# Start offset of the per-panel follow-up work in the five-product graph kernel

A Trainium2 kernel in raw Bass, reviewed for correctness before it was run.

## The reference

~~~python
import numpy as np
import jax
import jax.numpy as jnp
def _softmax(x, axis=-1):
    return jax.nn.softmax(x, axis=axis)
def _gelu(x):
    return jax.nn.gelu(x, approximate=True)
def _silu(x):
    return jax.nn.silu(x)
def _sigmoid(x):
    return jax.nn.sigmoid(x)
def _layernorm(x, axis=-1, eps=1e-05):
    m = jnp.mean(x, axis=axis, keepdims=True)
    v = jnp.var(x, axis=axis, keepdims=True)
    return (x - m) / jnp.sqrt(v + eps)
def _scatter_add(tgt, idx, src, axis=0):
    return tgt.at[idx].add(src)
def _segment_sum(src, seg, n):
    return jax.ops.segment_sum(src, seg, n)
kernel_name = 'mk_adj_preln_d2_adj_r2_030b0f'
def setup_inputs(seed: int=0):
    np.random.seed(seed)
    _w = jnp.asarray
    def _rec_inputs():
        import jax
        import jax.numpy as jnp
        _gk = jax.random.key(seed)
        x = -0.0005207 + 1.001 * jax.random.normal(jax.random.fold_in(_gk, 1), (4096, 128), jnp.float32)
        _a = jax.random.bernoulli(jax.random.fold_in(_gk, 2), 0.000488281, (4096, 4096))
        _a = jnp.logical_or(_a, jnp.swapaxes(_a, -1, -2))
        _a = jnp.logical_or(_a, jnp.eye(4096, dtype=bool))
        _af = _a.astype(jnp.float32)
        _af = _af * jax.random.uniform(jax.random.fold_in(_gk, 3), (4096, 4096), jnp.float32, 0.05, 1)
        adj = _af
        return (x, adj)
    x, adj = _rec_inputs()
    def _L0_gnn_setup():
        import jax, jax.numpy as jnp
        import numpy as np
        IN_DIM = 128
        OUT_DIM = 128
        N = 8192
        key = jax.random.key(seed)
        k_x, k_adj, k_w, k_b = jax.random.split(key, 4)
        x = jax.random.normal(k_x, (N, IN_DIM), dtype=jnp.float32)
        adj = jax.random.uniform(k_adj, (N, N), dtype=jnp.float32)
        bound = 1.0 / np.sqrt(2 * IN_DIM)
        W = jax.random.uniform(k_w, (OUT_DIM, 2 * IN_DIM), dtype=jnp.float32, minval=-bound, maxval=bound)
        b = jax.random.uniform(k_b, (OUT_DIM,), dtype=jnp.float32, minval=-bound, maxval=bound)
        return {'x': x, 'adj': adj, 'W': W, 'b': b}
    _L0_gnn_all = _L0_gnn_setup()
    _L0_gnn_in = {k: v for k, v in _L0_gnn_all.items() if k in ('W', 'b')}
    del _L0_gnn_all
    def _L1_gnn_setup():
        import jax, jax.numpy as jnp
        import numpy as np
        N, D_IN, D_HID, D_OUT, K = (5000, 128, 128, 128, 3)
        def cheb_conv(x, L, W, b):
            Tx0 = x
            out = Tx0 @ W[0]
            Tx1 = L @ x
            out = out + Tx1 @ W[1]
            for k in range(2, W.shape[0]):
                Tx2 = 2.0 * (L @ Tx1) - Tx0
                out = out + Tx2 @ W[k]
                Tx0, Tx1 = (Tx1, Tx2)
            return out + b
        key = jax.random.key(seed)
        ks = jax.random.split(key, 4)
        x = jax.random.normal(ks[0], (N, D_IN), dtype=jnp.float32)
        L = jax.random.normal(ks[1], (N, N), dtype=jnp.float32) / jnp.sqrt(jnp.float32(N))
        W0 = jax.random.normal(ks[2], (K, D_IN, D_HID), dtype=jnp.float32) / jnp.sqrt(jnp.float32(D_IN))
        b0 = jnp.zeros((D_HID,), dtype=jnp.float32)
        W1 = jax.random.normal(ks[3], (K, D_HID, D_OUT), dtype=jnp.float32) / jnp.sqrt(jnp.float32(D_HID))
        b1 = jnp.zeros((D_OUT,), dtype=jnp.float32)
        return {'x': x, 'L': L, 'W0': W0, 'b0': b0, 'W1': W1, 'b1': b1}
    _L1_gnn_all = _L1_gnn_setup()
    _L1_gnn_in = {k: v for k, v in _L1_gnn_all.items() if k in ('W0', 'b0', 'W1', 'b1')}
    del _L1_gnn_all
    return {'x': x, 'adj': adj, 'L0_gnn_W': _L0_gnn_in['W'], 'L0_gnn_b': _L0_gnn_in['b'], 'L1_gnn_W0': _L1_gnn_in['W0'], 'L1_gnn_b0': _L1_gnn_in['b0'], 'L1_gnn_W1': _L1_gnn_in['W1'], 'L1_gnn_b1': _L1_gnn_in['b1']}
def reference(x, adj, L0_gnn_W, L0_gnn_b, L1_gnn_W0, L1_gnn_b0, L1_gnn_W1, L1_gnn_b1):
    import jax
    import jax.numpy as jnp
    def _L0_gnn_ref(x, adj, W, b):
        import jax, jax.numpy as jnp
        import numpy as np
        IN_DIM = 128
        OUT_DIM = 128
        N = 8192
        h_N = jnp.matmul(adj, x)
        h_cat = jnp.concatenate([x, h_N], axis=-1)
        out = jnp.maximum(jnp.einsum('nd,od->no', h_cat, W) + b, 0.0)
        return out
    def _L1_gnn_ref(x, L, W0, b0, W1, b1):
        import jax, jax.numpy as jnp
        import numpy as np
        N, D_IN, D_HID, D_OUT, K = (5000, 128, 128, 128, 3)
        def cheb_conv(x, L, W, b):
            Tx0 = x
            out = Tx0 @ W[0]
            Tx1 = L @ x
            out = out + Tx1 @ W[1]
            for k in range(2, W.shape[0]):
                Tx2 = 2.0 * (L @ Tx1) - Tx0
                out = out + Tx2 @ W[k]
                Tx0, Tx1 = (Tx1, Tx2)
            return out + b
        h = jax.nn.elu(cheb_conv(x, L, W0, b0))
        h = jax.nn.elu(cheb_conv(h, L, W1, b1))
        return h
    h = jnp.maximum(_layernorm(x, axis=-1), 0.0)
    x = x + _L0_gnn_ref(h, adj, L0_gnn_W, L0_gnn_b)
    h = jnp.maximum(_layernorm(x, axis=-1), 0.0)
    x = x + _L1_gnn_ref(h, adj, L1_gnn_W0, L1_gnn_b0, L1_gnn_W1, L1_gnn_b1)
    return x
_drawn_inputs = setup_inputs
def setup_inputs(seed=0):
    import zlib
    import numpy as np
    out = dict(_drawn_inputs(seed))
    spreads = {'L1_gnn_b0': (0.0, 0.649), 'L1_gnn_b1': (0.0, 0.8)}
    factors = {}
    for name, (base, spread) in spreads.items():
        noise = np.random.default_rng([zlib.crc32(name.encode()), seed]).standard_normal(out[name].shape)
        drawn = base * np.exp(spread * noise) if base else spread * noise
        out[name] = jnp.asarray(drawn.astype(out[name].dtype))
    for name, factor in factors.items():
        out[name] = (out[name] * factor).astype(out[name].dtype)
    return out
~~~

## The kernel before

This version passed the check below.

~~~python
from contextlib import ExitStack
import concourse.bass as bass
from concourse import mybir
F32 = mybir.dt.float32
F32R = mybir.dt.float32r
ALU = mybir.AluOpType
ACT = mybir.ActivationFunctionType
P = 128
N = 4096
BLOCKS = N // P
PANEL = 1024
PANELS = N // PANEL
TILES = BLOCKS
KEPT = 15
KEPT_TILES = 2
LOADED = TILES - KEPT_TILES
GROUP = 512
GROUPS = N // GROUP
PAIRS = LOADED // 2
RAW_SLOTS = 5
SPLIT_SLOTS = 4
EPS = 1e-5
DIRECT_UNTIL = 28
DIRECT = (4,13,22)
LAG = 2
STAGGER = {"LN": 10, "MID": 12, "ELU": 12, "LAST": 12}
AFTER = ["LN", "MID", "ELU", "MID", "LAST"]
W_SELF, W_NEIGH = 0, 1
W_ZERO = {0: 2, 1: 5}
W_ONE = {0: 3, 1: 6}
W_TWO = {0: 4, 1: 7}
WEIGHTS = 8
def forward(product, first):
    return first if product == 0 else product % 2 == 1
def tile_at(product, first, i):
    return i if forward(product, first) else TILES - 1 - i
def panel_at(product, step):
    return step if product % 2 == 0 else (3 * step + 3) & 3
def half_at(product, g):
    return g if product % 2 == 0 else 1 - g
def slot_at(product, n, slots):
    return n % slots if product % 2 == 0 else slots - 1 - n % slots
def direct(product, first, i):
    return product == 0 and (i < DIRECT_UNTIL and i % 4 < 2 if first else i in DIRECT)
def loaded_number(i):
    return i if i < KEPT else i - KEPT_TILES
def place_of(q):
    return q if q < KEPT else q + KEPT_TILES
def pair_place(product, panel, g, again=0):
    if product < 0:
        return 2 * panel + g
    if product == 0:
        return GROUPS + 4 * panel + 2 * again + g
    return 3 * GROUPS + GROUPS * (product - 1) + 2 * panel + g
def build(nc, x, adj_pairs, adj_kept, w0t, w1, w2, b0, b1, b2, out):
    with ExitStack() as ctx:
        def sb(name, shape, dt=F32):
            return ctx.enter_context(nc.sbuf_tensor(name, shape, dt))
        def sem(name):
            return ctx.enter_context(nc.semaphore(name))
        s_hi = [sb(f"s_hi{i}", [P, N], F32R) for i in range(2)]
        s_lo = [sb(f"s_lo{i}", [P, N], F32R) for i in range(2)]
        rest = sb("rest", [P, N])
        xres = sb("xres", [P, N])
        raw = sb("raw", [P, RAW_SLOTS, 2 * PANEL])
        kept = sb("kept", [P, PANELS * KEPT_TILES * PANEL])
        a_hi = sb("a_hi", [P, SPLIT_SLOTS, PANEL], F32R)
        a_lo = sb("a_lo", [P, SPLIT_SLOTS, PANEL], F32R)
        w_hi = sb("w_hi", [P, WEIGHTS, P], F32R)
        w_lo = sb("w_lo", [P, WEIGHTS, P], F32R)
        pair_hi = sb("pair_hi", [P, GROUP], F32R)
        pair_lo = sb("pair_lo", [P, GROUP], F32R)
        pre = sb("pre", [P, GROUP])
        expo = sb("expo", [P, GROUP])
        act_out = sb("act_out", [P, GROUP])
        opening = [act_out, pre]
        ident = sb("ident", [P, P])
        bias0 = sb("bias0", [P, P])
        bias_col = sb("bias_col", [P, 2])
        plain = sb("plain", [P, len(DIRECT) * P])
        eps = sb("eps", [P, 1])
        warm = sb("warm", [P, 1])
        stats = sb("stats", [P, BLOCKS, 6])
        meanvar = sb("meanvar", [P, BLOCKS, 2])
        std = sb("std", [P, BLOCKS])
        rstd = sb("rstd", [P, BLOCKS])
        shift = sb("shift", [P, BLOCKS])
        sums = ctx.enter_context(nc.psum_tensor("sums", [P, 2 * PANEL], F32))
        small_a = [ctx.enter_context(nc.psum_tensor(f"small_a{i}", [P, GROUP], F32)) for i in range(2)]
        small_b = [ctx.enter_context(nc.psum_tensor(f"small_b{i}", [P, GROUP], F32)) for i in range(2)]
        x_loaded = [sem(f"x_loaded{i}") for i in range(GROUPS)]
        w_loaded = sem("w_loaded")
        bias_loaded = sem("bias_loaded")
        raw_loaded = [sem(f"raw_loaded{i}") for i in range(RAW_SLOTS)]
        kept_loaded = sem("kept_loaded")
        zeros_ready = sem("zeros_ready")
        ident_ready = sem("ident_ready")
        eps_ready = sem("eps_ready")
        w_sub = sem("w_sub")
        w_made = sem("w_made")
        w_hi_ready = sem("w_hi_ready")
        w_lo_ready = sem("w_lo_ready")
        hi_ready = sem("hi_ready")
        lo_ready = sem("lo_ready")
        tile_used = sem("tile_used")
        pair_hi_ready = sem("pair_hi_ready")
        pair_lo_ready = sem("pair_lo_ready")
        pair_used = sem("pair_used")
        stat_hi_ready = sem("stat_hi_ready")
        stat_lo_ready = sem("stat_lo_ready")
        rest_ready = sem("rest_ready")
        plain_ready = sem("plain_ready")
        pre_ready = sem("pre_ready")
        res_ready = sem("res_ready")
        stats_ready = sem("stats_ready")
        meanvar_ready = sem("meanvar_ready")
        std_ready = sem("std_ready")
        rstd_ready = sem("rstd_ready")
        shift_ready = sem("shift_ready")
        neg_ready = sem("neg_ready")
        expo_ready = sem("expo_ready")
        norm_ready = sem("norm_ready")
        elu_ready = sem("elu_ready")
        turned = sem("turned")
        out_ready = sem("out_ready")
        stored = sem("stored")
        def used(product, step, i):
            return (product * PANELS + step) * TILES + i + 1
        def splits(product, step, i):
            if product == 0 and isinstance(step, int) and step == 0:
                return sum(not direct(0, True, n) for n in range(i + 1))
            if product:
                return (used(product, step, i) - SPLIT_SLOTS * product - DIRECT_UNTIL // 2
                        - (PANELS - 1) * len(DIRECT))
            return (TILES - len(DIRECT)) * step + (i + 1 - sum(n <= i for n in DIRECT)
                                                   - DIRECT_UNTIL // 2 + len(DIRECT))
        def splits_before(product):
            return splits(product - 1, PANELS - 1, TILES - 1)
        def loads(product, step, q):
            return (PAIRS // RAW_SLOTS * PANELS - 1) * product + PAIRS // RAW_SLOTS * step + q // RAW_SLOTS + 1
        def stat(product, k):
            return (product + 1) * GROUPS + k + 1
        rest_count = stat
        def norms(product, k):
            return (product + 1) * GROUPS + k + 1
        def elus(product, k):
            return 1 + (GROUPS if product == 4 else 0) + k + 1
        def residuals(k):
            return 1 + k + 1
        def turns(product, k):
            return {-1: 0, 0: 1, 2: 2, 4: 3}[product] * GROUPS + k + 1
        def cols(product, step, g):
            return bass.ds(panel_at(product, step) * PANEL + half_at(product, g) * GROUP, GROUP)
        def sum_cols(step, half):
            return bass.ds((step % 2) * PANEL + half * GROUP, GROUP)
        def blk(b):
            return slice(b * P, (b + 1) * P)
        def source(product, first, step, i):
            t = tile_at(product, first, i)
            if KEPT <= t < KEPT + KEPT_TILES:
                return kept[:, bass.ds((panel_at(product, step) * KEPT_TILES + t - KEPT) * PANEL, PANEL)]
            half = loaded_number(t) % 2
            return raw[:, slot_at(product, loaded_number(i) // 2, RAW_SLOTS), half * PANEL:(half + 1) * PANEL]
        def conv(product):
            return 0 if product < 3 else 1
        block = ctx.enter_context(nc.Block())
        @block.sync
        def _(sp):
            def load(product, first, step, q):
                if q >= RAW_SLOTS:
                    before = [place_of(2 * (q - RAW_SLOTS) + n) for n in range(2)]
                    if any(direct(product, first, i) for i in before):
                        sp.wait_ge(tile_used, used(product, step, before[1]))
                    elif product and first and before[1] < SPLIT_SLOTS:
                        sp.wait_ge(lo_ready, splits_before(product))
                    else:
                        sp.wait_ge(lo_ready, splits(product, step, before[1]))
                elif not first:
                    before = place_of(2 * (q + PAIRS - RAW_SLOTS) + 1)
                    if product == 0:
                        sp.wait_ge(tile_used, used(product, step - 1, before))
                    else:
                        sp.wait_ge(lo_ready, splits(product, step - 1, before))
                pair = q if forward(product, first) else PAIRS - 1 - q
                slot = slot_at(product, q, RAW_SLOTS)
                sp.dma_start(raw[:, slot, :], adj_pairs[bass.ds(panel_at(product, step) * PAIRS + pair, 1), :, :]
                             ).then_inc(raw_loaded[slot], 16)
            def load_kept(first, step):
                if not first:
                    sp.wait_ge(kept_loaded, 16 * step)
                sp.dma_start(kept[:, bass.ds(step * KEPT_TILES * PANEL, KEPT_TILES * PANEL)],
                             adj_kept[bass.ds(step, 1), :, :]).then_inc(kept_loaded, 16)
            def load_x(k):
                sp.dma_start(xres[:, k * GROUP:(k + 1) * GROUP],
                             x[:, k * GROUP:(k + 1) * GROUP]).then_inc(x_loaded[k], 16)
            def store(step):
                for g in range(2):
                    sp.wait_ge(out_ready, 2 * step + g + 1)
                    where = bass.ds(step * PANEL + g * GROUP, GROUP)
                    sp.dma_start(out[:, where], xres[:, where]).then_inc(stored, 16)
            def panel_loads(product, first, step):
                for q in range(RAW_SLOTS if product and first else 0, PAIRS):
                    load(product, first, step, q)
                    if product == 0 and first and q % 2 == 0 and q // 2 + 2 < GROUPS:
                        load_x(q // 2 + 2)
                    if product == 0 and q == KEPT // 2 - RAW_SLOTS:
                        load_kept(first, step)
                    if product == 4 and not first and q == PAIRS - 2:
                        store(step - 1)
            load_x(0)
            load_x(1)
            for product in range(5):
                panel_loads(product, True, 0)
                with sp.Fori(1, PANELS) as step:
                    panel_loads(product, False, step)
            store(PANELS - 1)
            sp.wait_ge(stored, 16 * GROUPS)
        @block.gpsimd
        def _(pool):
            nc.gpsimd.memset(eps[:], EPS).then_inc(eps_ready, 1)
            nc.gpsimd.memset(expo[:], 0.0).then_inc(elu_ready, 1)
            nc.gpsimd.memset(pre[:], 0.0).then_inc(res_ready, 1)
            nc.gpsimd.memset(ident[:], 0.0).then_inc(zeros_ready, 1)
            pool.wait_ge(zeros_ready, 1)
            nc.gpsimd.affine_select(out=ident[:], in_=ident[:], compare_op=ALU.not_equal, fill=1.0,
                                    base=0, pattern=[[-1, P]], channel_multiplier=1
                                    ).then_inc(ident_ready, 1)
        @block.scalar
        def _(act):
            def split_hi(product, first, step, i):
                if (product and first and i < SPLIT_SLOTS) or direct(product, first, i):
                    return
                t = tile_at(product, first, i)
                if KEPT <= t < KEPT + KEPT_TILES:
                    if product == 0:
                        act.wait_ge(kept_loaded, 16 * (step + 1))
                else:
                    q = loaded_number(i) // 2
                    if not (product and first and q < RAW_SLOTS):
                        act.wait_ge(raw_loaded[slot_at(product, q, RAW_SLOTS)], 16 * loads(product, step, q))
                if not (product == 0 and first and i < SPLIT_SLOTS):
                    act.wait_ge(tile_used, used(product, step, i - SPLIT_SLOTS))
                nc.scalar.activation(a_hi[:, slot_at(product, i, SPLIT_SLOTS), :], source(product, first, step, i),
                                     ACT.Copy).then_inc(hi_ready, 1)
            def sums_to_pair(product, step, g):
                act.wait_ge(tile_used, used(product, step, TILES - 1))
                act.wait_ge(pair_used, pair_place(product, step, g))
                nc.scalar.activation(pair_hi[:], sums[:, sum_cols(step, half_at(product, g))],
                                     ACT.Copy).then_inc(pair_hi_ready, 1)
            def norm_std(n, first):
                act.wait_ge(meanvar_ready, n)
                nc.scalar.activation(std[:, first:first + 4], meanvar[:, first:first + 4, 1], ACT.Sqrt,
                                     bias=eps[:]).then_inc(std_ready, 1)
            def norm_opening(k):
                act.wait_ge(shift_ready, k + 1)
                if k == 1:
                    act.wait_ge(res_ready, 1)
                if k >= 2:
                    act.wait_ge(turned, k - 1)
                    act.wait_ge(stat_lo_ready, k - 1)
                    act.wait_ge(tile_used, used(0, 0, 4 * (k - 2) + 1))
                for b in range(4):
                    last = nc.scalar.activation(opening[k % 2][:, blk(b)], xres[:, (4 * k + b) * P:(4 * k + b + 1) * P],
                                                ACT.Relu, bias=shift[:, 4 * k + b:4 * k + b + 1],
                                                scale=rstd[:, 4 * k + b:4 * k + b + 1])
                last.then_inc(norm_ready, 1)
                act.wait_ge(norm_ready, k + 1)
                nc.scalar.activation(s_hi[0][:, k * GROUP:(k + 1) * GROUP], opening[k % 2][:],
                                     ACT.Copy).then_inc(stat_hi_ready, 1)
                for n, i in enumerate(DIRECT):
                    t = tile_at(0, False, i)
                    if t // 4 == k:
                        nc.scalar.activation(plain[:, blk(n)], opening[k % 2][:, blk(t % 4)],
                                             ACT.Copy).then_inc(plain_ready, 1)
            def norm_apply(product, step, g, first):
                k = 2 * step + g
                act.wait_ge(shift_ready, norms(product, k))
                act.wait_ge(turned, norms(product, k - 1))
                act.wait_ge(stat_lo_ready, stat(product, k - 1))
                for b in range(4):
                    last = nc.scalar.activation(act_out[:, blk(b)],
                                                xres[:, bass.ds(step * PANEL + (4 * g + b) * P, P)], ACT.Relu,
                                                bias=shift[:, first + b:first + b + 1],
                                                scale=rstd[:, first + b:first + b + 1])
                last.then_inc(norm_ready, 1)
                act.wait_ge(norm_ready, norms(product, k))
                nc.scalar.activation(s_hi[(product + 1) % 2][:, cols(0, step, g)], act_out[:],
                                     ACT.Copy).then_inc(stat_hi_ready, 1)
            def turned_to_pair(product, step, g):
                act.wait_ge(turned, turns(product, 2 * step + g))
                act.wait_ge(pair_used, pair_place(product, step, g, 1))
                nc.scalar.activation(pair_hi[:], small_a[g][:], ACT.Copy).then_inc(pair_hi_ready, 1)
            def stat_high(product, step, g):
                nc.scalar.activation(s_hi[(product + 1) % 2][:, cols(product, step, g)], small_a[g][:],
                                     ACT.Copy).then_inc(stat_hi_ready, 1)
            def rest_from_product(product, step, g):
                act.wait_ge(pair_used, pair_place(product, step, g, 1) + 1)
                if product == 0:
                    act.wait_ge(bias_loaded, 48)
                c = 0 if product == 0 else 1
                nc.scalar.activation(rest[:, cols(product, step, g)], small_b[g][:], ACT.Identity,
                                     bias=bias_col[:, c:c + 1]).then_inc(rest_ready, 1)
            def after(product, step, i):
                kind = AFTER[product]
                for g in range(2):
                    k = 2 * step + g
                    s = i - LAG - STAGGER[AFTER[product]] * g
                    if kind in ("LN", "MID") and s == 0:
                        sums_to_pair(product, step, g)
                    if kind == "LN" and s == 9:
                        norm_std(norms(0, k), 4 * g)
                    if kind == "LN" and s == 12:
                        norm_apply(product, step, g, 4 * g)
                    if kind == "LN" and s == 15:
                        turned_to_pair(product, step, g)
                    if kind == "LN" and s == 19:
                        rest_from_product(product, step, g)
                    if kind == "MID" and s == 4:
                        act.wait_ge(pair_used, pair_place(product, step, g) + 1)
                        stat_high(product, step, g)
                    if kind in ("ELU", "LAST") and s == 1:
                        n = elus(product, k)
                        act.wait_ge(pre_ready, GROUPS + n - 1)
                        act.wait_ge(elu_ready, n - 1)
                        nc.scalar.activation(expo[:], pre[:], ACT.Relu, scale=-1.0).then_inc(neg_ready, 1)
                        act.wait_ge(neg_ready, n - 1)
                        nc.scalar.activation(expo[:], expo[:], ACT.Exp, scale=-1.0).then_inc(expo_ready, 1)
                    if kind == "ELU" and s == 6:
                        act.wait_ge(turned, turns(product, k))
                        stat_high(product, step, g)
                    if kind == "ELU" and s == 7:
                        act.wait_ge(pair_used, pair_place(product, step, g))
                        nc.scalar.activation(pair_hi[:], act_out[:], ACT.Copy).then_inc(pair_hi_ready, 1)
                    if kind == "ELU" and s == 12:
                        rest_from_product(product, step, g)
            act.dma_start(rest[:, 0:2 * P], w0t).then_inc(w_loaded, 16)
            act.dma_start(rest[:, 2 * P:5 * P], w1).then_inc(w_loaded, 16)
            act.dma_start(rest[:, 5 * P:8 * P], w2).then_inc(w_loaded, 16)
            act.dma_start(bias0[:], b0).then_inc(bias_loaded, 16)
            act.dma_start(bias_col[:, 0:1], b1).then_inc(bias_loaded, 16)
            act.dma_start(bias_col[:, 1:2], b2).then_inc(bias_loaded, 16)
            act.wait_ge(eps_ready, 1)
            nc.scalar.activation(warm[:], eps[:], ACT.Sqrt)
            norm_std(1, 0)
            norm_opening(0)
            norm_std(2, 4)
            for i in range(TILES):
                k, r = i // 4, i % 4
                split_hi(0, True, 0, i)
                if i == 0:
                    act.wait_ge(w_made, 1)
                    nc.scalar.activation(w_hi[:, :, :], rest[:, 0:WEIGHTS * P].rearrange("p (w n) -> p w n", n=P),
                                         ACT.Copy).then_inc(w_hi_ready, 1)
                if r == 1:
                    turned_to_pair(-1, k // 2, k % 2)
                if r == 2 and k + 1 < GROUPS:
                    norm_opening(k + 1)
                if r == 2 and k + 2 < GROUPS:
                    norm_std(k + 3, 4 * k + 8)
            for product in range(5):
                if product:
                    for i in range(TILES):
                        split_hi(product, True, 0, i)
                        after(product - 1, PANELS - 1, i)
                with act.Fori(1, PANELS) as step:
                    for i in range(TILES):
                        split_hi(product, False, step, i)
                        after(product, step - 1, i)
            for i in range(TILES):
                after(4, PANELS - 1, i)
        @block.vector
        def _(dve):
            def split_lo(product, first, step, i):
                if (product and first and i < SPLIT_SLOTS) or direct(product, first, i):
                    return
                dve.wait_ge(hi_ready, splits(product, step, i))
                slot = slot_at(product, i, SPLIT_SLOTS)
                nc.vector.tensor_tensor(a_lo[:, slot, :], source(product, first, step, i),
                                        a_hi[:, slot, :].bitcast(F32), ALU.subtract).then_inc(lo_ready, 1)
            def pair_low(product, step, g, src, again=0):
                dve.wait_ge(pair_hi_ready, pair_place(product, step, g, again) + 1)
                nc.vector.tensor_tensor(pair_lo[:], src, pair_hi[:].bitcast(F32),
                                        ALU.subtract).then_inc(pair_lo_ready, 1)
            def stat_low(product, step, g, src):
                dve.wait_ge(stat_hi_ready, stat(product, 2 * step + g))
                buf, where = (product + 1) % 2, cols(max(product, 0), step, g)
                nc.vector.tensor_tensor(s_lo[buf][:, where], src, s_hi[buf][:, where].bitcast(F32),
                                        ALU.subtract).then_inc(stat_lo_ready, 1)
            def norm_stats(step, g, first):
                for b in range(4):
                    last = nc.vector.bn_stats(stats[:, first + b, :],
                                              xres[:, bass.ds(step * PANEL + (4 * g + b) * P, P)])
                last.then_inc(stats_ready, 1)
            def norm_meanvar(first):
                for b in range(4):
                    last = nc.vector.bn_aggr(meanvar[:, first + b, :], stats[:, first + b, :])
                last.then_inc(meanvar_ready, 1)
            def norm_scale(n, first):
                where = slice(first, first + 4)
                dve.wait_ge(std_ready, n)
                nc.vector.reciprocal(rstd[:, where], std[:, where]).then_inc(rstd_ready, 1)
                dve.wait_ge(rstd_ready, n)
                nc.vector.scalar_tensor_tensor(out=shift[:, where], in0=meanvar[:, where, 0], scalar=-1.0,
                                               in1=rstd[:, where], op0=ALU.mult, op1=ALU.mult
                                               ).then_inc(shift_ready, 1)
            def rest_opening(k):
                dve.wait_ge(pair_used, k + 1)
                if k == 0:
                    dve.wait_ge(bias_loaded, 48)
                for b in range(4):
                    last = nc.vector.tensor_tensor(rest[:, k * GROUP + b * P:k * GROUP + (b + 1) * P],
                                                   small_b[k % 2][:, blk(b)], bias0[:], ALU.add)
                last.then_inc(rest_ready, 1)
            def ahead(product, step, i):
                for g in range(2):
                    k = 2 * step + g
                    s = i - LAG - STAGGER[AFTER[product]] * g
                    if AFTER[product] == "LN" and s == 6:
                        dve.wait_ge(res_ready, residuals(k))
                    if AFTER[product] == "LN" and s == 8:
                        dve.wait_ge(stats_ready, norms(0, k))
            def after(product, step, i):
                kind = AFTER[product]
                for g in range(2):
                    k = 2 * step + g
                    s = i - LAG - STAGGER[AFTER[product]] * g
                    here = cols(product, step, g)
                    panel_sums = sums[:, sum_cols(step, half_at(product, g))]
                    if kind in ("LN", "MID") and s == 0:
                        pair_low(product, step, g, panel_sums)
                    if kind == "LN" and s == 4:
                        dve.wait_ge(pair_used, pair_place(product, step, g) + 1)
                        dve.wait_ge(rest_ready, GROUPS)
                        dve.wait_ge(res_ready, residuals(k) - 1)
                        nc.vector.tensor_tensor(pre[:], small_a[g][:], rest[:, here], ALU.add).then_inc(pre_ready, 1)
                    if kind == "LN" and s == 5:
                        dve.wait_ge(pre_ready, k + 1)
                        nc.vector.scalar_tensor_tensor(out=xres[:, here], in0=pre[:], scalar=0.0,
                                                       in1=xres[:, here], op0=ALU.max,
                                                       op1=ALU.add).then_inc(res_ready, 1)
                    if kind == "LN" and s == 6:
                        norm_stats(step, g, 4 * g)
                    if kind == "LN" and s == 8:
                        norm_meanvar(4 * g)
                    if kind == "LN" and s == 10:
                        norm_scale(norms(0, k), 4 * g)
                    if kind == "LN" and s == 13:
                        stat_low(product, step, g, act_out[:])
                    if kind == "LN" and s == 16:
                        pair_low(product, step, g, small_a[g][:], 1)
                    if kind == "MID" and s == 4:
                        stat_low(product, step, g, small_a[g][:])
                    if kind == "MID" and s == 8:
                        dve.wait_ge(pair_used, pair_place(product, step, g) + 1)
                        dve.wait_ge(rest_ready, rest_count(product - 1, GROUPS - 1))
                        nc.vector.tensor_tensor(rest[:, here], small_b[g][:], rest[:, here],
                                                ALU.add).then_inc(rest_ready, 1)
                    if kind in ("ELU", "LAST"):
                        n = elus(product, k)
                        if s == 0:
                            dve.wait_ge(tile_used, used(product, step, TILES - 1))
                            dve.wait_ge(rest_ready, rest_count(product - 1, GROUPS - 1))
                            dve.wait_ge(elu_ready, n - 1)
                            nc.vector.tensor_tensor(pre[:], panel_sums, rest[:, here], ALU.add).then_inc(pre_ready, 1)
                        if s == 3:
                            dve.wait_ge(expo_ready, n - 1)
                            dve.wait_ge(turned, turns(product, k) - 1)
                            dve.wait_ge(pair_lo_ready, pair_place(2, step, g) if product == 2
                                        else pair_place(3, PANELS - 1, 1) + 1)
                            nc.vector.scalar_tensor_tensor(out=act_out[:], in0=expo[:], scalar=1.0, in1=pre[:],
                                                           op0=ALU.subtract, op1=ALU.max).then_inc(elu_ready, 1)
                    if kind == "ELU" and s == 6:
                        stat_low(product, step, g, small_a[g][:])
                    if kind == "ELU" and s == 9:
                        pair_low(product, step, g, act_out[:])
                    if kind == "LAST" and s == 7:
                        dve.wait_ge(turned, turns(product, k))
                        nc.vector.tensor_tensor(xres[:, here], small_a[g][:], xres[:, here],
                                                ALU.add).then_inc(out_ready, 1)
            for k in range(2):
                dve.wait_ge(x_loaded[k], 16)
                norm_stats(0, k, 4 * k)
                dve.wait_ge(stats_ready, k + 1)
                norm_meanvar(4 * k)
                norm_scale(k + 1, 4 * k)
            stat_low(-1, 0, 0, opening[0][:])
            for i in range(TILES):
                k, r = i // 4, i % 4
                split_lo(0, True, 0, i)
                if i == 0:
                    dve.wait_ge(w_loaded, 48)
                    raw_w = rest[:, 0:WEIGHTS * P].rearrange("p (w n) -> p w n", n=P)
                    for c in range(2):
                        last = nc.vector.tensor_tensor(raw_w[:, W_ZERO[c], :], raw_w[:, W_ZERO[c], :],
                                                       raw_w[:, W_TWO[c], :], ALU.subtract)
                    last.then_inc(w_sub, 1)
                    dve.wait_ge(w_sub, 1)
                    for c in range(2):
                        last = nc.vector.tensor_scalar(raw_w[:, W_TWO[c], :], raw_w[:, W_TWO[c], :], 2.0, None,
                                                       ALU.mult)
                    last.then_inc(w_made, 1)
                    dve.wait_ge(w_hi_ready, 1)
                    nc.vector.tensor_tensor(w_lo[:, :, :], raw_w, w_hi[:, :, :].bitcast(F32),
                                            ALU.subtract).then_inc(w_lo_ready, 1)
                if r == 0 and k + 2 < GROUPS:
                    dve.wait_ge(x_loaded[k + 2], 16)
                    norm_stats((k + 2) // 2, k % 2, 4 * k + 8)
                if r == 1:
                    pair_low(-1, k // 2, k % 2, small_a[k % 2][:])
                    if k + 2 < GROUPS:
                        dve.wait_ge(stats_ready, k + 3)
                        norm_meanvar(4 * k + 8)
                if r == 2 and k + 1 < GROUPS:
                    stat_low(-1, (k + 1) // 2, (k + 1) % 2, opening[(k + 1) % 2][:])
                if r == 3:
                    if k == 1:
                        dve.wait_ge(w_lo_ready, 1)
                    if k:
                        rest_opening(k - 1)
                    if k + 2 < GROUPS:
                        norm_scale(k + 3, 4 * k + 8)
            rest_opening(GROUPS - 1)
            for product in range(5):
                if product:
                    for i in range(TILES):
                        ahead(product - 1, PANELS - 1, i)
                        split_lo(product, True, 0, i)
                        after(product - 1, PANELS - 1, i)
                with dve.Fori(1, PANELS) as step:
                    for i in range(TILES):
                        ahead(product, step - 1, i)
                        split_lo(product, False, step, i)
                        after(product, step - 1, i)
            for i in range(TILES):
                after(4, PANELS - 1, i)
        @block.tensor
        def _(pe):
            def multiply(product, first, step, i):
                buf, t, slot = product % 2, tile_at(product, first, i), slot_at(product, i, SPLIT_SLOTS)
                fresh = not (product and first and i < SPLIT_SLOTS)
                if first:
                    pe.wait_ge(stat_lo_ready, stat(product - 1, i // 4))
                def part(weights, moving, start=False, stop=False):
                    for half in range(2):
                        last = nc.tensor.matmul(sums[:, sum_cols(step, half)], weights[:, blk(t)],
                                                moving[:, slot, half * GROUP:(half + 1) * GROUP],
                                                start=start, stop=stop)
                    return last
                if fresh:
                    pe.wait_ge(hi_ready, splits(product, step, i))
                part(s_lo[buf], a_hi, start=(i == 0))
                part(s_hi[buf], a_hi)
                if fresh:
                    pe.wait_ge(lo_ready, splits(product, step, i))
                part(s_hi[buf], a_lo, stop=(i == TILES - 1)).then_inc(tile_used, 1)
            def pair_rows(dst, w):
                for b in range(4):
                    nc.tensor.matmul(dst[:, blk(b)], pair_hi[:, blk(b)], w_hi[:, w, :], start=True, stop=False)
                    nc.tensor.matmul(dst[:, blk(b)], pair_hi[:, blk(b)], w_lo[:, w, :], start=False, stop=False)
                    last = nc.tensor.matmul(dst[:, blk(b)], pair_lo[:, blk(b)], w_hi[:, w, :], start=False, stop=True)
                return last
            def pair_columns(dst, w):
                nc.tensor.matmul(dst[:], w_lo[:, w, :], pair_hi[:], start=True, stop=False)
                nc.tensor.matmul(dst[:], w_hi[:, w, :], pair_hi[:], start=False, stop=False)
                return nc.tensor.matmul(dst[:], w_hi[:, w, :], pair_lo[:], start=False, stop=True)
            def multiply_direct(first, step, i):
                t = tile_at(0, first, i)
                if KEPT <= t < KEPT + KEPT_TILES:
                    pe.wait_ge(kept_loaded, 16 * (step + 1))
                else:
                    q = loaded_number(i) // 2
                    pe.wait_ge(raw_loaded[q % RAW_SLOTS], 16 * loads(0, step, q))
                if first:
                    pe.wait_ge(norm_ready, i // 4 + 1)
                    weights = opening[i // 4 % 2][:, blk(i % 4)]
                else:
                    pe.wait_ge(plain_ready, len(DIRECT))
                    weights = plain[:, blk(DIRECT.index(i))]
                tile = source(0, first, step, i)
                for half in range(2):
                    last = nc.tensor.matmul(sums[:, sum_cols(step, half)], weights,
                                            tile[:, half * GROUP:(half + 1) * GROUP], start=(i == 0), stop=False)
                last.then_inc(tile_used, 1)
            def turn(dst, src=act_out):
                for b in range(4):
                    last = nc.tensor.transpose(dst[:, blk(b)], src[:, blk(b)], ident[:])
                last.then_inc(turned, 1)
            def after(product, step, i):
                kind = AFTER[product]
                for g in range(2):
                    k = 2 * step + g
                    s = i - LAG - STAGGER[AFTER[product]] * g
                    if kind == "LN" and s == 0:
                        pe.wait_ge(pair_lo_ready, pair_place(product, step, g) + 1)
                        pair_rows(small_a[g], W_NEIGH).then_inc(pair_used, 1)
                    if kind == "LN" and s == 12:
                        pe.wait_ge(norm_ready, norms(product, k))
                        pe.wait_ge(pre_ready, k + 1)
                        turn(small_a[g])
                    if kind == "LN" and s == 16:
                        pe.wait_ge(pair_lo_ready, pair_place(product, step, g, 1) + 1)
                        pe.wait_ge(rest_ready, rest_count(product, k) - 2)
                        pair_columns(small_b[g], W_ZERO[0]).then_inc(pair_used, 1)
                    if kind == "MID" and s == 0:
                        pe.wait_ge(pair_lo_ready, pair_place(product, step, g) + 1)
                        pe.wait_ge(stat_lo_ready, stat(product, k) - 2)
                        pe.wait_ge(rest_ready, rest_count(product, k) - 2)
                        pair_rows(small_a[g], W_TWO[conv(product)])
                        pair_columns(small_b[g], W_ONE[conv(product)]).then_inc(pair_used, 1)
                    if kind in ("ELU", "LAST") and s == 4:
                        pe.wait_ge(elu_ready, elus(product, k))
                        if product == 2:
                            pe.wait_ge(stat_lo_ready, stat(product, k) - 2)
                        turn(small_a[g])
                    if kind == "ELU" and s == 10:
                        pe.wait_ge(pair_lo_ready, pair_place(product, step, g) + 1)
                        pe.wait_ge(rest_ready, rest_count(product, k) - 2)
                        pair_columns(small_b[g], W_ZERO[1]).then_inc(pair_used, 1)
            pe.wait_ge(ident_ready, 1)
            pe.wait_ge(norm_ready, 1)
            turn(small_a[0], opening[0])
            for i in range(TILES):
                k, r = i // 4, i % 4
                if direct(0, True, i):
                    multiply_direct(True, 0, i)
                else:
                    multiply(0, True, 0, i)
                if r == 2:
                    if k == 0:
                        pe.wait_ge(w_lo_ready, 1)
                    pe.wait_ge(pair_lo_ready, k + 1)
                    if k >= 2:
                        pe.wait_ge(rest_ready, k - 1)
                    pair_rows(small_b[k % 2], W_SELF).then_inc(pair_used, 1)
                if r == 3 and k + 1 < GROUPS:
                    pe.wait_ge(norm_ready, k + 2)
                    if k >= 1:
                        pe.wait_ge(pair_lo_ready, k)
                    turn(small_a[(k + 1) % 2], opening[(k + 1) % 2])
            for product in range(5):
                if product:
                    for i in range(TILES):
                        multiply(product, True, 0, i)
                        after(product - 1, PANELS - 1, i)
                with pe.Fori(1, PANELS) as step:
                    for i in range(TILES):
                        if direct(product, False, i):
                            multiply_direct(False, step, i)
                        else:
                            multiply(product, False, step, i)
                        after(product, step - 1, i)
            for i in range(TILES):
                after(4, PANELS - 1, i)
def kernel(**inputs):
    import numpy as np
    import concourse.bacc as bacc
    from concourse import mybir as mb
    from concourse.bass_utils import run_bass_kernel_spmd
    a = {k: np.asarray(v) for k, v in inputs.items()}
    def rows(m):
        return np.ascontiguousarray(m.reshape(-1, P, P).transpose(1, 0, 2).reshape(P, -1))
    tiles = a["adj"].reshape(PANELS, PANEL, TILES, P).transpose(0, 2, 3, 1)
    def pairs(some):
        return np.ascontiguousarray(some.reshape(-1, 2, P, PANEL).transpose(0, 2, 1, 3)).reshape(-1, P, 2 * PANEL)
    arrays = {
        "x": rows(a["x"]),
        "adj_pairs": pairs(np.concatenate([tiles[:, :KEPT], tiles[:, KEPT + KEPT_TILES:]], axis=1)),
        "adj_kept": pairs(tiles[:, KEPT:KEPT + KEPT_TILES]),
        "w0t": rows(a["L0_gnn_W"].T),
        "w1": rows(a["L1_gnn_W0"].reshape(-1, P)),
        "w2": rows(a["L1_gnn_W1"].reshape(-1, P)),
        "b0": np.ascontiguousarray(np.broadcast_to(a["L0_gnn_b"], (P, P))),
        "b1": a["L1_gnn_b0"].reshape(P, 1),
        "b2": a["L1_gnn_b1"].reshape(P, 1),
    }
    nc = bacc.Bacc("TRN2", target_bir_lowering=False, num_devices=1,
                   dynamic_dma_scratch_size=1024)
    args = [nc.dram_tensor(f"in_{k}", v.shape, mb.dt.from_np(v.dtype), kind="ExternalInput").ap()
            for k, v in arrays.items()]
    out = nc.dram_tensor("out", (P, N), F32, kind="ExternalOutput").ap()
    build(nc, *args, out)
    r = run_bass_kernel_spmd(nc, [{f"in_{k}": v for k, v in arrays.items()}], core_ids=[0])
    got = r.results[0]["out"]
    return np.ascontiguousarray(got.reshape(P, BLOCKS, P).transpose(1, 0, 2)).reshape(N, P)
~~~

## The change

The kernel runs five products with the 4096x4096 adjacency, four panels of 32 tiles each. The follow-up work of a finished panel (layer norm, small weight products, ELU, residual) is interleaved into the tile loop of the next panel. `LAG` sets how many tiles of the new panel go first: `LAG` + 1. Raising it from 2 to 3 gives ACT and DVE one more tile of splitting before they turn to the finished sums, so that TensorE has more work queued across the panel boundary.

~~~diff
--- before.py
+++ after.py
@@ -21,9 +21,9 @@
 SPLIT_SLOTS = 4
 EPS = 1e-5
 DIRECT_UNTIL = 28
 DIRECT = (4,13,22)
-LAG = 2
+LAG = 3
 STAGGER = {"LN": 10, "MID": 12, "ELU": 12, "LAST": 12}
 AFTER = ["LN", "MID", "ELU", "MID", "LAST"]
 W_SELF, W_NEIGH = 0, 1
 W_ZERO = {0: 2, 1: 5}
~~~

## The check

The check is the build for the chip, then a run in the instruction-level simulator with its race detector on. The run must end, and the outputs must be finite and agree with the reference within bounds. The ways it can end:

A. it passes
B. a data race: two accesses to the same memory (SBUF, PSUM or DRAM) that nothing orders, a PSUM bank conflict among them
C. a semaphore race: a wait that different increments can meet, or an increment or clear that is not ordered with a wait and can change what the wait sees
D. deadlock or hang: instructions wait on each other for ever, whether the build finds the cycle, the simulator stops, or the run times out
E. NaN or inf turns up in an output or on the way
F. wrong values: finite, but they differ from the reference by more than the check allows
G. a read of memory that was never written or still holds another tile's data, or an access out of bounds
H. the build refuses the kernel: no space, an operand or instruction that the hardware rules do not allow, or a check of the builder such as low-precision accumulation
I. the chip stops the program with an error

## The review, before the run

Every follow-up stage fires when `s = i - LAG - STAGGER[AFTER[product]] * g` equals a literal, with `i` in `range(TILES)`, so `i` is at most 31. A stage whose `i` would be 32 is never emitted, so the last stage of each kind must be checked first.

**Last stages for g = 1, LAG = 3**
- MID: the last is s == 8 (DVE), at i = 8+3+12 = 23. Safe.
- ELU: the last is s == 12 (ACT), at i = 27. Safe.
- LAST: the last is s == 7, at i = 22. Safe.
- LN: PE s == 16 falls at i = 29, which is safe. ACT `if kind == "LN" and s == 19: rest_from_product(product, step, g)` needs i = 19+3+10 = 32, which does not exist. With LAG = 2 it was i = 31, the last tile.

After product 0, `rest_from_product` is therefore emitted for g = 0 only. Each panel adds one `rest_ready` where the counts assume two.

**Counting `rest_ready`.** The opening gives 8, from `rest_opening` on DVE. PE at LN s == 16 waits `rest_count(product, k) - 2`, which is 7 + k for product 0.
- Step 1 trip (panel 0): k = 0 needs 7 and k = 1 needs 8; both are met. ACT adds one for k = 0 at i = 22, giving 9. Nothing is added for k = 1.
- Step 2 trip (panel 1): k = 2 needs 9, which is met. ACT adds one for k = 2 at i = 22, giving 10. k = 3 needs 10 at i = 29; it is met, though by k = 2's increment instead of k = 1's.
- Step 3 trip (panel 2): k = 4 needs 11 at i = 19, and the count is 10. The next increment is ACT's k = 4 at i = 22. That instruction first waits `pair_used >= pair_place(0, 2, 0, 1) + 1` = 19, which only the blocked `pair_columns` can supply.

PE and ACT then wait on each other. No more `tile_used` arrives, so the splits stop after four slots; DVE and the loads follow. Even without this cycle, DVE's MID wait for `rest_count(0, GROUPS - 1)` = 16 could not be met, because the total would be 12.

**Could something else be reported first, before step 3?**
- `small_b[1]`: k = 3 overwrites the k = 1 result that nobody read. Both writes are PE's, in order, and the last opening read is covered by the wait for 8. No race.
- `rest`: the missing stage is a writer. After the opening and until the hang, only the opening values are read, in `pre`, behind `rest_ready >= GROUPS`. No unwritten read.
- `rest_ready` increments: DVE's eight come before ACT's first, through `pre_ready`, `turn`, `turned_to_pair` and `pair_used`. ACT's own are in order, so no semaphore race appears.
- `sums`: the half is reused two panels later. PE's s == 0 waits on `pair_lo_ready`, at i = 3 and 13, order the evacuation first.
- `pair_hi`/`pair_lo`: the order rows g0, rows g1, columns g0, columns g1 falls at i = 3, 13, 19, 29 and still matches `pair_place`.
- `small_a`, `act_out`, `pre`: every engine shifts by the same one tile, so their relative order and waits are unchanged.
- `a_hi`/`a_lo`, `raw` and `kept` do not depend on `LAG`.
- `s_lo` for product 1's first panel: `stat_low` for k = 7 falls at i = 26, before PE needs it at i = 28. This would be safe.
- Space, shapes, dtypes and numerics are untouched. The omitted stage leaves a kernel that still builds as instructions.

The place that deserves the least trust is the LN stage at s == 19 for g = 1, which had no slack at the old offset.

Chances: A 1%, B 2%, C 2%, D 92%, E 0.5%, F 1%, G 1%, H 0.5%, I 0%.

Forecast: D.

## The result

The version deadlocked.

~~~text
DeadlockException: Deadlock detected!
simulate(): machine quiescent with 14 timeline(s) still parked — deadlock:
  core 0 I-1456: parked on SemWait { wait: SyncWait { sync_type: semaphore, id: 128, ant_name: Some("pair_used"), wait_mode: sem_ge_reg, wait_value: None, wait_reg: Some("Activation_tmp_1453") }, receive_overhead_ns: 4 }
  core 0 I-266: parked on SemWait { wait: SyncWait { sync_type: semaphore, id: 124, ant_name: Some("lo_ready"), wait_mode: sem_ge_imm, wait_value: Some(105), wait_reg: None }, receive_overhead_ns: 0 }
  core 0 I-3412: parked on SemWait { wait: SyncWait { sync_type: semaphore, id: 123, ant_name: Some("hi_ready"), wait_mode: sem_ge_reg, wait_value: None, wait_reg: Some("DVE_tmp_3409") }, receive_overhead_ns: 7 }
  core 0 I-3414: parked on DeviceAcquire { device: Engine { engine: DVE, component: WAIT_STAGE }, role: OTHER, parts: DeviceParts { mask: 65535, mode: 0 } }
  core 0 I-3416: parked on DeviceAcquire { device: Engine { engine: DVE, component: WAIT_STAGE }, role: OTHER, parts: DeviceParts { mask: 65535, mode: 0 } }
  core 0 I-3418: parked on DeviceAcquire { device: Engine { engine: DVE, component: WAIT_STAGE }, role: OTHER, parts: DeviceParts { mask: 65535, mode: 0 } }
  core 0 I-5372: parked on DeviceAcquire { device: Engine { engine: PE, component: WAIT_STAGE }, role: OTHER, parts: DeviceParts { mask: 65535, mode: 0 } }
  core 0 I-5372: parked on SemWait { wait: SyncWait { sync_type: semaphore, id: 131, ant_name: Some("rest_ready"), wait_mode: sem_ge_reg, wait_value: None, wait_reg: Some("PE_tmp_5369") }, receive_overhead_ns: 29 }
  core 0 I-5373: parked on DeviceAcquire { device: Engine { engine: PE, component: WAIT_STAGE }, role: OTHER, parts: DeviceParts { mask: 65535, mode: 0 } }
  core 0 I-5374: parked on DeviceAcquire { device: Engine { engine: PE, component: WAIT_STAGE }, role: OTHER, parts: DeviceParts { mask: 65535, mode: 0 } }
  core 0 I-5376: parked on DeviceAcquire { device: Engine { engine: PE, component: WAIT_STAGE }, role: OTHER, parts: DeviceParts { mask: 65535, mode: 0 } }
  core 0 I-8328: parked on SemWait { wait: SyncWait { sync_type: semaphore, id: 96, ant_name: Some("barrier_Pool_Activation_PE_DVE_SP_gather"), wait_mode: sem_ge_imm, wait_value: Some(4), wait_reg: None }, receive_overhead_ns: 8 }
  Core 0: ACT waits for PE, PE waits for ACT.
  The program has branches, so an instruction said to be still to come may never run.
[cut]
~~~

## The repair

A later version passed the same check. Against the failing version:

~~~diff
--- before.py
+++ after.py
@@ -22,7 +22,7 @@
 EPS = 1e-5
 DIRECT_UNTIL = 28
 DIRECT = (4,13,22)
-LAG = 3
+LAG = 2
 STAGGER = {"LN": 10, "MID": 12, "ELU": 12, "LAST": 12}
 AFTER = ["LN", "MID", "ELU", "MID", "LAST"]
 W_SELF, W_NEIGH = 0, 1
@@ -325,10 +325,10 @@
                         nc.scalar.activation(expo[:], pre[:], ACT.Relu, scale=-1.0).then_inc(neg_ready, 1)
                         act.wait_ge(neg_ready, n - 1)
                         nc.scalar.activation(expo[:], expo[:], ACT.Exp, scale=-1.0).then_inc(expo_ready, 1)
-                    if kind == "ELU" and s == 6:
+                    if kind == "ELU" and s == 7:
                         act.wait_ge(turned, turns(product, k))
                         stat_high(product, step, g)
-                    if kind == "ELU" and s == 7:
+                    if kind == "ELU" and s == 8:
                         act.wait_ge(pair_used, pair_place(product, step, g))
                         nc.scalar.activation(pair_hi[:], act_out[:], ACT.Copy).then_inc(pair_hi_ready, 1)
                     if kind == "ELU" and s == 12:
@@ -462,7 +462,7 @@
                             dve.wait_ge(rest_ready, rest_count(product - 1, GROUPS - 1))
                             dve.wait_ge(elu_ready, n - 1)
                             nc.vector.tensor_tensor(pre[:], panel_sums, rest[:, here], ALU.add).then_inc(pre_ready, 1)
-                        if s == 3:
+                        if s == 2:
                             dve.wait_ge(expo_ready, n - 1)
                             dve.wait_ge(turned, turns(product, k) - 1)
                             dve.wait_ge(pair_lo_ready, pair_place(2, step, g) if product == 2
@@ -607,12 +607,12 @@
                         pe.wait_ge(rest_ready, rest_count(product, k) - 2)
                         pair_rows(small_a[g], W_TWO[conv(product)])
                         pair_columns(small_b[g], W_ONE[conv(product)]).then_inc(pair_used, 1)
-                    if kind in ("ELU", "LAST") and s == 4:
+                    if kind in ("ELU", "LAST") and s == 2:
                         pe.wait_ge(elu_ready, elus(product, k))
                         if product == 2:
                             pe.wait_ge(stat_lo_ready, stat(product, k) - 2)
                         turn(small_a[g])
-                    if kind == "ELU" and s == 10:
+                    if kind == "ELU" and s == 8:
                         pe.wait_ge(pair_lo_ready, pair_place(product, step, g) + 1)
                         pe.wait_ge(rest_ready, rest_count(product, k) - 2)
                         pair_columns(small_b[g], W_ZERO[1]).then_inc(pair_used, 1)
~~~

## Which parts matter

Each of these was run through the same check:

- only the part of the repair at lines 25 to 25 (from `LAG = 3`) of the failing version: passed the check
- only the part of the repair at lines 328 to 331 (from `if kind == "ELU" and s == 6:`) of the failing version: deadlocked, as before
- only the part of the repair at lines 465 to 465 (from `if s == 3:`) of the failing version: deadlocked, as before
- only the part of the repair at lines 610 to 610 (from `if kind in ("ELU", "LAST") and s == 4:`) of the failing version: deadlocked, as before
- only the part of the repair at lines 615 to 615 (from `if kind == "ELU" and s == 10:`) of the failing version: deadlocked, as before

## Why

**The fault.** `LAG = 3` pushes one follow-up stage past the end of the tile loop. Follow-up stages are emitted in Python for `i` in `range(TILES)`, so `i` is at most 31. A stage exists only if `s = i - LAG - STAGGER[AFTER[product]] * g` hits its literal. On ACT, `if kind == "LN" and s == 19:` with g = 1 needs i = 19 + 3 + 10 = 32. No such tile exists, so `rest_from_product` is left out for every odd half of product 0, with no error. With `LAG = 2` it fell on i = 31, the last tile.

**Counts.** `rest_ready` gets 8 from `rest_opening`. Each panel of product 0 should add 2 and now adds 1. Before `pair_columns(small_b[g], W_ZERO[0]).then_inc(pair_used, 1)`, PE waits `rest_count(product, k) - 2`, which is 7 + k.

- Trip step = 1 (k = 0, 1) needs 7 and 8; ACT then makes the count 9.
- Trip step = 2 (k = 2, 3) needs 9 and 10; ACT makes it 10 at i = 22, before PE's k = 3 stage at i = 29 needs it.
- Trip step = 3 (k = 4) needs 11, and the count is 10.

**Code order in trip step = 3.**

- PE, at i = 19, issues tile 19's matmuls. It then waits `rest_ready` >= 11, and only behind that wait would `pair_columns` raise `pair_used` from 18 to 19.
- ACT, at i = 22, skips the split because tile 22 is in `DIRECT`. It then enters `rest_from_product` for k = 4 and waits `pair_used` >= 19. Only behind that wait stands its `rest_ready` increment.

Each increment lies behind its own engine's wait, and no other engine raises either semaphore at this point. This is "ACT waits for PE, PE waits for ACT", on `rest_ready` and `pair_used` as printed.

**The others follow.** ACT never issues the split of tile 23, so DVE parks on `hi_ready`. `lo_ready` has reached 96 (tile 21). That frees SP's last load of the panel, so SP moves on to product 1 and waits for `splits_before(1)` = 18 + 3 * 29 = 105. The printed "wait_value: Some(105)" agrees, and it places the stall in the last panel of product 0. Pool has finished and waits at the closing barrier.

**The repair.** `LAG = 2` alone passed. It puts the g = 1 stage back on i = 31, so by the end of product 0's follow-up all 16 increments of `rest_ready` (8 from the opening, 8 from ACT) and all eight of ACT's writes of `rest` occur. That is a cure: it restores missing work, and does not merely satisfy a wait. The other four parts retime ELU and LAST stages, which belong to products 2 and 4. The run stops in product 0, and each of those parts alone deadlocked as before, so they have nothing to do with this fault.

**Not settled.** The register-held wait values are not printed; 11 and 19 come from counting the code. Keeping `LAG = 3` and moving the ACT stage from s == 19 to s == 18 would put it on i = 31 and should remove this deadlock. That is not run, nor is it shown whether anything else fails at `LAG = 3`.

## On a chip

Yes, the same program would hang on a chip: PE and ACT each wait on a semaphore that only the other's blocked instruction would raise. This rests on the code's increment and wait counts; the Trainium skill's page "Debugging Trainium Hangs" lists an unsatisfiable set of semaphore waits among the usual causes of a kernel hang. No chip run is shown.

## The review in hindsight

The review was right in letter and cause. The deciding step was to add up the last stage of each kind against i = 31. It found that ACT's s == 19 "needs i = 19+3+10 = 32, which does not exist". It then counted `rest_ready` trip by trip to 10 against 11, and found PE's and ACT's increments behind each other's waits. The run names the same two semaphores.

One step is inexact: "No more `tile_used` arrives, so the splits stop after four slots; DVE and the loads follow." Slots are not what stops the splits. PE has issued tile 19 before it blocks, so `used(product, step, i - SPLIT_SLOTS)` for tile 23 is met. ACT stops because it is itself parked in `rest_from_product` at i = 22, ahead of tile 23's split in its own order. DVE's park on `hi_ready` fits this. The loads do not stop in that panel either: the last one needs only tile 21's `lo_ready`, and SP reaches product 1, as its wait for 105 shows. This does not change the outcome.

## What to carry to other kernels

When stages are placed by comparing a shifted loop index with literals, a larger shift can drop a stage without any error. After changing such an offset, compute the largest index of every stage on every engine and compare it with the loop's last index. Then recount each semaphore that the stages raise, over all trips: here one missing increment per panel went unnoticed for two trips and deadlocked the third.
